# A change to a kernel

A Trainium2 kernel in raw Bass. Each change is traced through the code before it is run; then its result is given, and at the end why.

## The inputs

From the reference program:

~~~python
kernel_name = 'mk_early_fusion_d1_tok_img4096_r4_9c5c8c'
~~~

The reference program's inputs, by name, type and shape:

~~~text
x: float32 [16, 128, 64, 2]
txt: float32 [16, 77, 1024]
L0_tok_log_dt: float32 [128]
L0_tok_B: float32 [128, 64, 2]
L0_tok_inv_A_real: float32 [128, 64]
L0_tok_A_imag: float32 [128, 64]
L0_attn_Wqkv: float32 [1024, 1088]
L0_attn_Wo: float32 [1024, 1024]
L0_ffn_base_W: float32 [1024, 1024]
L0_ffn_base_b: float32 [1024]
L0_ffn_router_W: float32 [15, 1024]
L0_ffn_router_b: float32 [15]
L0_ffn_A: float32 [8, 16, 1024]
L0_ffn_B: float32 [8, 1024, 16]
L0_ffn_expert_map: int32 [15]
~~~

## The kernel

This version passes the check below. Parts that the changes do not touch are left out, as marked.

~~~python
import math
from contextlib import ExitStack
import numpy as np
import concourse.bass as bass
from concourse import mybir
F32, F32R, I32 = mybir.dt.float32, mybir.dt.float32r, mybir.dt.int32
ALU, ACT, AX = mybir.AluOpType, mybir.ActivationFunctionType, mybir.AxisListType
SEQS, CH, STATES = 16, 128, 64
TXT, DM = 77, 1024
S = CH + TXT
TOK = SEQS * S
HEADS, HD = 32, 32
KC = DM // 128
# ... lines 14 to 23 left out
PT = 2 * S
SLOTS = 9
BANKS = 3
GH = 8
UNITS = 8
TILES = [(0, 0, CH), (0, CH, TXT), (1, 0, CH), (1, CH, TXT)]
# ... lines 30 to 32 left out
NEWTON = 3
def wait_count(eng, sem, count):
    if isinstance(count, int) and count <= 0:
        return
    eng.wait_ge(sem, count)
def wait_apart(eng, sem, count, met, met_count=1):
    if isinstance(count, int):
        wait_count(eng, sem, count)
        return
    value = eng.to_reg(count)
    eng.wait_ge(met, met_count)
    eng.wait_ge(sem, value)
class Chain:
    def __init__(self, eng, sem, base=0, met=None):
        self.eng, self.sem, self.base, self.n, self.met = eng, sem, base, 0, met
    def issued(self, ins):
        self.n += 1
        ins.then_inc(self.sem, 1)
    def wait(self, apart=False):
        if apart:
            wait_apart(self.eng, self.sem, self.base + self.n, self.met)
        else:
            self.eng.wait_ge(self.sem, self.base + self.n)
# ... lines 56 to 62 left out
RSQRT_LINKS = 1 + 3 * NEWTON
def rsqrt_step(nc, k, y, v, t):
    if k == 0:
        return nc.vector.tensor_scalar(y.bitcast(I32), v.bitcast(I32), -0.5, RSQRT_GUESS, ALU.mult, ALU.add)
    if k % 3 == 1:
        return nc.vector.tensor_tensor(t, y, y, ALU.mult)
    if k % 3 == 2:
        return nc.vector.scalar_tensor_tensor(out=t, in0=t, scalar=-0.5, in1=v, op0=ALU.mult, op1=ALU.mult)
    return nc.vector.scalar_tensor_tensor(out=y, in0=t, scalar=1.5, in1=y, op0=ALU.add, op1=ALU.mult)
# ... lines 72 to 78 left out
    link(v.scalar_tensor_tensor(out=r, in0=n, scalar=-0.693359375, in1=x, op0=ALU.mult, op1=ALU.add))
    link(v.scalar_tensor_tensor(out=r, in0=n, scalar=0.693359375 - math.log(2.0), in1=r, op0=ALU.mult, op1=ALU.add))
    link(v.tensor_scalar(y, r, 1.0 / 5040, None, ALU.mult))
    for k in (6, 5, 4, 3, 2, 1):
        link(v.scalar_tensor_tensor(out=y, in0=y, scalar=1.0 / math.factorial(k), in1=r, op0=ALU.add, op1=ALU.mult))
    link(v.tensor_scalar(n.bitcast(I32), n, 2.0 ** 23, 127 * 2.0 ** 23, ALU.mult, ALU.add))
    link(v.scalar_tensor_tensor(out=y, in0=y, scalar=1.0, in1=n, op0=ALU.add, op1=ALU.mult))
def mixer_block(nc, ctx, io, W):
    def sb(name, shape, dt=F32):
        return ctx.enter_context(nc.sbuf_tensor(name, shape, dt))
    def sem(name):
        return ctx.enter_context(nc.semaphore(name))
    xre, xim = sb("xre", [128, CH, SEQS]), sb("xim", [128, CH, SEQS])
    par = sb("par", [128, 5, CH])
# ... lines 93 to 99 left out
    stage = sb("w_stage", [128, 2, DM])
# ... lines 101 to 103 left out
    w_loaded = [sem("w_loaded0"), sem("w_loaded1")]
    w_hi, w_lo = sem("w_hi"), sem("w_lo")
    chain, mag_ready = sem("mix_dve_chain"), sem("mag_ready")
# ... lines 107 to 116 left out
    PIECES = KC + 1
# ... lines 118 to 334 left out
def attention_block(nc, ctx, io, W):
    def sb(name, shape, dt=F32):
        return ctx.enter_context(nc.sbuf_tensor(name, shape, dt))
    def pb(name, shape):
        return ctx.enter_context(nc.psum_tensor(name, shape, F32))
    def sem(name):
        return ctx.enter_context(nc.semaphore(name))
    ident = W["ident"]
    wq = [W["wq_hi"][:, 0:KC * DM].rearrange("p (k m) -> p k m", k=KC), W["wq_lo"][:, 0:KC * DM].rearrange("p (k m) -> p k m", k=KC)]
    wkv = [w[:, KC * DM:(KC + 1) * DM].rearrange("p (k m) -> p k m", k=KC) for w in (W["wq_hi"], W["wq_lo"])]
    ht = sb("ht", [128, 4, DM])
    stats, mv = sb("stats", [128, 4, 2, 6]), sb("mv", [128, 4, 2])
    rstd, rtmp, veps = sb("rstd", [128, 4]), sb("rtmp", [128, 4]), sb("veps", [128, 4])
    xT = [sb("xT_hi", [128, KC, PT], F32R), sb("xT_lo", [128, KC, PT], F32R)]
    q_hi, q_lo = sb("q_hi", [128, 2, PT], F32R), sb("q_lo", [128, 2, PT], F32R)
    QR = 3 * HD + 4
# ... lines 351 to 358 left out
    PTR = sb("PTR", [128, 2, GH, S + TXT])
# ... lines 360 to 362 left out
    pt = [pb(f"pt{i}", [128, 512]) for i in range(2)]
    av = pb("av", [128, 512])
    pr = [pb(f"pr{i}", [128, 512]) for i in range(BANKS)]
    const_loaded, const_ready = sem("att_const_loaded"), sem("att_const_ready")
# ... lines 367 to 379 stand in the diff
    rows_ready = sem("rows_ready")
    wo_hi, wo_lo = sem("wo_hi"), sem("wo_lo")
# ... lines 382 to 384 left out
    Q_SLOT = [MAIN.index(("q", k)) for k in range(KC)]
    KV_SLOT = MAIN.index("kv")
    MAIN_BANK = [0, 1, 0, 1, 0, 1, 0, 1, 2]
# ... lines 388 to 394 stand in the diff
            if slot + back * SLOTS - lag in SCORE_SLOT:
                return back, SCORE_SLOT.index(slot + back * SLOTS - lag)
# ... lines 397 to 400 left out
    def wo_piece(last, slot, i, after=0):
        turn = GH * slot + i - after
        return SPLIT_AT.index(turn) if last is None and turn in SPLIT_AT else None
# ... lines 404 to 414 left out
        for slot in range(SLOTS):
# ... lines 416 to 424 left out
    with nc.Block() as block:
        @block.sync
        def _(sp):
            def load_h(p, s):
                c, t0, n = TILES[s]
                r0 = p * PT + (c * S + t0)
                sp.dma_start(ht[0:n, s, :], io["h_dram"][bass.ds(r0, n), :]).then_inc(h_loaded[s], 16)
            def stack_q(p, k):
                g, r = k // 2, k % 2
                wait_apart(sp, main_read, SLOTS * p + Q_SLOT[k] + 1, const_loaded, 32)
# ... lines 435 to 438 left out
            def store_att(p, j):
                g, b = j // 2, j % 2
                sp.wait_ge(att_copied, 8 * p + j + 1)
                dst = io["att_dram"].rearrange("(k p) t -> p k t", p=128)[:, 2 * g:2 * g + 2, bass.ds(p * PT + b * S, S)]
                sp.dma_start(dst, att[:, b, :, :]).then_inc(att_stored[b], 16)
            def load_wo(k):
                src = io["Wo"][k * 128:(k + 1) * 128, :] if k < KC else io["BT"]
# ... lines 446 to 456 stand in the diff
                    if last is None and slot == 1:
                        for k in range(4, 8):
                            sp.wait_ge(wo_lo, k - 3)
                            load_wo(k)
                    if last is None and slot == 2:
                        for q in att_stored:
                            sp.wait_ge(q, 16 * UNITS // 2)
                        for t in range(2):
                            sp.dma_start(W["at"][:, t], io["att_dram"].rearrange("(k p) t -> p k t", p=128)[:, :, t * 128:(t + 1) * 128]).then_inc(W["a_loaded"][t], 16)
# ... lines 466 to 479 left out
            for s in att_stored:
                sp.wait_ge(s, 16 * PAIRS * UNITS // 2)
# ... lines 482 to 484 left out
        def _(pe):
            def scores(p, j, i):
                g, b = j // 2, j % 2
                if i == 0:
                    for q in q_stacked:
                        pe.wait_ge(q, 16 * STACKS * (4 * p + g + 1))
                    if j == 0:
                        pe.wait_ge(main_read, SLOTS * p + KV_SLOT + 1)
                    if isinstance(p, int) and p + j == 0:
                        pe.wait_ge(rows_ready, 3)
                n = 64 * p + 8 * j + i
                wait_count(pe, scores_biased, n - 1)
                bank, q = sc[i % 2], Qs[0:QR, g % 2, i, b * S:(b + 1) * S]
                nc.tensor.matmul(bank[:, 0:CH], q[:, 0:CH], Ks[0:QR, g // 2, b, 0:CH], start=True, stop=True)
                nc.tensor.matmul(bank[0:TXT, CH:CH + S + 1], q[:, CH:S], Ks[0:QR, g // 2, b, :],
                                 start=True, stop=True).then_inc(scores_done, 1)
# ... lines 501 to 507 stand in the diff
                nc.tensor.transpose(bank[0:TXT, S:S + TXT], src[0:TXT, 2 * CH:CH + S],
# ... lines 509 to 515 stand in the diff
                for q in range(4):
                    rows = slice(32 * q, 32 * q + 32)
                    nc.tensor.matmul(o[rows, 0:2 * S], V0[:, b, :], PT0[:, j % 2, q:q + 5:4, :], start=True, stop=False)
# ... lines 519 to 522 left out
                last.then_inc(av_done, 1)
            def three(out, w, cols, i):
                for m, (a, x) in enumerate(((0, 0), (0, 1), (1, 0))):
                    last = nc.tensor.matmul(out, w[a][:, i, cols], xT[x][:, i, :], start=(i == 0 and m == 0),
# ... lines 527 to 542 stand in the diff
                for c in range(2):
                    nc.tensor.transpose(pr[VT_BANK][:, 64 * c:64 * c + HD], vT[96:128, c * S:c * S + CH], ident[96:128, 96:128])
                    last = nc.tensor.transpose(pr[VT_BANK][0:TXT, 64 * c + HD:64 * c + 2 * HD],
                                               vT[96:128, c * S + CH:(c + 1) * S], ident[96:128, 96:128])
                last.then_inc(vt_turned, 1)
            def main_step(p, slot, what, i):
                if i == 0:
# ... lines 550 to 564 stand in the diff
                else:
                    last = three(out, wq, slice(128 * what[1], 128 * what[1] + 128), i)
                if i == KC - 1:
                    last.then_inc(main_done, 1)
            def body(p, first, last):
                for slot, main, sj, tj, aj in slots(p, first, last):
                    for i in range(GH):
                        if sj is not None:
                            scores(*sj, i)
                        turning = tj if i >= 4 else aj
                        if turning is not None:
# ... lines 576 to 583 stand in the diff
            for i in range(KC):
                turn_ln(0, i)
            visit(body)(pe)
        @block.scalar
        def _(act):
            def exp_head(p, j, i):
                act.wait_ge(scores_biased, 64 * p + 8 * j + i + 1)
                for t, (rows, cols) in enumerate(((slice(0, CH), slice(0, CH)), (slice(0, TXT), slice(CH, CH + S)))):
                    at = (rows, j % 2, i // 4, t, slice(i % 4, i % 4 + 1))
                    last = nc.scalar.activation(P[rows, j % 2, i, cols], P[rows, j % 2, i, cols], ACT.Exp, scale=-1.0,
                                                bias=nmax[at], accum_out=den[at])
# ... lines 595 to 601 stand in the diff
                if what == "kv":
                    wait_count(act, scores_done, 64 * p)
                    if isinstance(p, int) and p == 0:
                        act.wait_ge(rows_ready, 2)
                    for v in range(2):
                        nc.scalar.activation(Ks[0:96, v, :, 0:S], src[0:96, 0:PT].rearrange("p (b t) -> p b t", b=2), ACT.Copy)
                    nc.scalar.activation(vT[96:128, :], src[96:128, 0:PT], ACT.Copy).then_inc(main_hi, 1)
                else:
# ... lines 610 to 632 stand in the diff
                            wait_count(act, att_stored[j % 2], 16 * (4 * q + j // 2))
                            nc.scalar.activation(att[:, j % 2].rearrange("p c t -> p (c t)"), av[:, 0:2 * S], ACT.Copy).then_inc(att_copied, 1)
            act.wait_ge(const_ready, 1)
            for i in range(KC):
                hi_ln(0, i)
# ... lines 638 to 646 stand in the diff
                        pool.wait_ge(recip_done, 16 * q + 2 * j + half + 1)
                        for t, (n, cols) in enumerate(((CH, slice(0, CH)), (TXT, slice(CH, CH + S)))):
                            w = P[0:n, j % 2, 4 * half:4 * half + 4, cols]
                            r = rden[0:n, j % 2, half, t, :].unsqueeze(2).to_broadcast((n, 4, cols.stop - cols.start))
                            lastp = nc.gpsimd.tensor_tensor(w, w, r, ALU.mult)
                        lastp.then_inc(probs_ready, 1)
            nc.gpsimd.memset(Ks[:].bitcast(F32), 0.0).then_inc(rows_ready, 1)
            pool.wait_ge(rows_ready, 1)
            pool.wait_ge(const_loaded, 32)
# ... lines 656 to 667 stand in the diff
            def bias_head(p, j, i):
                wait_apart(dve, scores_done, 64 * p + 8 * j + i + 1, const_loaded, 32)
                for t, (n, cols, m) in enumerate(((CH, slice(0, CH), slice(CH, 2 * CH)), (TXT, slice(CH, CH + S), slice(0, S)))):
# ... lines 671 to 673 left out
            def recip(p, j, half):
                dve.wait_ge(exp_done, 64 * p + 8 * j + 4 * half + 4)
                v.reciprocal(rden[:, j % 2, half], den[:, j % 2, half]).then_inc(recip_done, 1)
            def copy_turned(p, j, i):
                dve.wait_ge(transposed, 64 * p + 8 * j + i + 1)
                if i == 0:
                    wait_count(dve, av_done, 8 * p + j - 1)
# ... lines 681 to 687 stand in the diff
                if what == "kv":
                    rows = src[HD:2 * HD, 0:PT].rearrange("p (b t) -> p b t", b=2)
                    for var in range(2):
                        at = Ks[HD:2 * HD, var, :, 0:S]
                        lastv = v.tensor_tensor(at, rows, at.bitcast(F32), ALU.subtract)
                    lastv.then_inc(main_read, 1)
                else:
                    k = what[1]
                    v.scalar_tensor_tensor(out=q_lo[:, k % 2, :], in0=src[:, 0:PT], scalar=-SCALE,
                                           in1=q_hi[:, k % 2, :].bitcast(F32), op0=ALU.mult, op1=ALU.subtract).then_inc(main_read, 1)
            def copy_v(p):
                dve.wait_ge(vt_turned, p + 1)
                wait_count(dve, av_done, 8 * p)
                src = pr[VT_BANK][:, 0:128].rearrange("p (b t d) -> p b t d", b=2, t=2)
                v.tensor_copy(V0[:], src[:, :, 0, :])
                v.tensor_copy(V1[0:TXT], src[0:TXT, :, 1, :]).then_inc(vt_read, 1)
            def ln_stats(p, step, link):
                s, part = step // 3, step % 3
# ... lines 706 to 710 left out
                else:
                    link.wait(apart=True)
                    link.issued(v.bn_aggr(mv[0:n, s, :], stats[0:n, s].rearrange("p a b -> p (a b)")))
            def ln_rstd(step, link):
# ... lines 715 to 743 stand in the diff
                        if k is not None:
                            dve.wait_ge(wo_hi, k + 1)
                            v.tensor_tensor(part_of(W["wq_lo"], k), ht[:, k % 4, :], part_of(W["wq_hi"], k).bitcast(F32),
                                            ALU.subtract).then_inc(wo_lo, 1)
# ... lines 748 to 751 left out
                        if last is False:
                            turn = GH * slot + i
                            if STATS_AT <= turn < STATS_AT + 12:
                                ln_stats(p + 1, turn - STATS_AT, link)
# ... lines 756 to 766 stand in the diff
            for bank in pt:
                v.memset(bank[:, 0:S + TXT], 0.0)
            dve.wait_ge(const_loaded, 32)
            link = Chain(dve, chain, met=const_ready)
            v.memset(PTR[:, 0, 0, 0:1], 0.0).then_inc(const_ready, 1)
            for step in range(12):
                ln_stats(0, step, link)
# ... lines 774 to 780 stand in the diff
def mlp_block(nc, ctx, io, W):
    def sb(name, shape, dt=F32):
        return ctx.enter_context(nc.sbuf_tensor(name, shape, dt))
    def pb(name):
        return ctx.enter_context(nc.psum_tensor(name, [128, 512], F32))
    def sem(name):
        return ctx.enter_context(nc.semaphore(name))
# ... lines 788 to 796 stand in the diff
    def part(hi_lo, off, n, w):
# ... lines 798 to 804 stand in the diff
    aT = [sb("aT_hi", [128, 2, KC, 128], F32R), sb("aT_lo", [128, 2, KC, 128], F32R)]
    h2 = sb("h2", [128, 2, DM])
    xn = sb("xn", [128, DM])
    xT = [sb("x2T_hi", [128, KC, 128], F32R), sb("x2T_lo", [128, KC, 128], F32R)]
    stats, mv, rstd, rtmp, veps = sb("stats2", [128, 2, 6]), sb("mv2", [128, 2]), sb("rstd2", [128, 1]), sb("rtmp2", [128, 1]), sb("veps2", [128, 1])
    lg, m8, nm = sb("lg", [128, ROUTES]), sb("m8", [128, 8]), sb("nm", [128, 1])
    ex, e8, er, dn, rd = sb("ex", [128, ROUTES]), sb("e8", [128, 8]), sb("er", [128, ROUTES]), sb("dn", [128, 1]), sb("rd", [128, 1])
# ... lines 812 to 819 stand in the diff
    a_hi, a_lo, wo_done, wo_read = sem("a_hi"), sem("a_lo"), sem("wo_done"), sem("wo_read")
    x_ready, biased = sem("x2_ready"), sem("h2_biased")
# ... lines 822 to 828 stand in the diff
        size = lambda t: 128 if t < FULL else (REST if t == FULL else 0)
# ... lines 830 to 837 left out
    with nc.Block() as block:
        @block.sync
        def _(sp):
# ... lines 841 to 843 left out
            def load_att(t, par, n):
                wait_count(sp, a_lo, t - 1)
                sp.dma_start(at[:, par, :, 0:n], io["att_dram"].rearrange("(k p) t -> p k t", p=128)[:, :, bass.ds(t * 128, n)]).then_inc(a_loaded[par], 16)
            def load_res(t, par, n):
                sp.dma_start(h2[0:n, par, :], io["h_dram"][bass.ds(t * 128, n), :]).then_inc(r_loaded[par], 16)
            srcs = [io["base_WT"][k * 128:(k + 1) * 128, :] for k in range(KC)]
            srcs += [io["ARW"][:, k * KC // 2:(k + 1) * KC // 2, :] for k in range(2)]
            load_res(0, 0, 128)
# ... lines 852 to 861 stand in the diff
                if n2:
                    load_att(t + 2, par, n2)
                sp.wait_ge(out_ready, t + 1)
                sp.dma_start(io["out"][bass.ds(t * 128, n), :], h2[0:n, par, :]).then_inc(out_stored[par], 16)
# ... lines 866 to 869 left out
            sp.wait_ge(out_stored[0], 16 * ((FULL + 2) // 2))
# ... lines 871 to 883 stand in the diff
                nc.tensor.transpose(z_ps[:, 0:n], z[0:n, :], ident[0:n, 0:n]).then_inc(zT_done, 1)
            def attn_out(t, par, n, between=None):
# ... lines 886 to 891 left out
                three(wo_ps[1], n, a, wo, slice(512, 1024), KC).then_inc(wo_done, 1)
            def transpose_x(t, n):
                pe.wait_ge(x_ready, t + 1)
                wait_count(pe, xT_lo, 2 * t)
# ... lines 896 to 899 left out
            def body(t, par, half_t, n, n1, n2):
                first = isinstance(t, int) and t == 0
# ... lines 902 to 923 stand in the diff
            visit(pe, body)
        @block.scalar
        def _(act):
            def x_hi(t, n):
                for half in range(2):
                    act.wait_ge(xT_done, 2 * t + half + 1)
                    src = x_ps[half][:, :].rearrange("p (q t) -> p q t", q=4)[:, :, 0:n]
                    nc.scalar.activation(xT[0][:, 4 * half:4 * half + 4, 0:n], src, ACT.Copy).then_inc(xT_hi, 1)
            def a_split(half_t, t, par, n):
                act.wait_ge(a_loaded[par], 16 * half_t + 16)
                wait_count(act, wo_done, t - 1)
                nc.scalar.activation(aT[0][:, par, :, 0:n], at[:, par, :, 0:n], ACT.Copy).then_inc(a_hi, 1)
            def body(t, par, half_t, n, n1, n2):
# ... lines 937 to 939 left out
                nc.scalar.activation(zT[0][:, 0:n], z_ps[:, 0:n], ACT.Copy).then_inc(zT_hi, 1)
# ... lines 941 to 944 left out
            a_split(0, 0, 0, 128)
# ... lines 946 to 953 stand in the diff
        def _(pool):
            def add_bias(t, par, n):
                pool.wait_ge(x_ready, t + 1)
                nc.gpsimd.tensor_tensor(h2[0:n, par, :], h2[0:n, par, :], base_b[0:n, :], ALU.add).then_inc(biased, 1)
# ... lines 958 to 965 left out
        def _(dve):
            v = nc.vector
            def residual_ln(t, par, half_t, n, link):
# ... lines 969 to 971 left out
                v.tensor_tensor(h2[0:n, par, 512:1024], wo_ps[1][0:n, :], h2[0:n, par, 512:1024], ALU.add).then_inc(wo_read, 1)
# ... lines 973 to 979 left out
                v.tensor_scalar(xn[0:n, :], h2[0:n, par, :], mv[0:n, 0:1], rstd[0:n, 0:1], ALU.subtract, ALU.mult).then_inc(x_ready, 1)
            def att_lo(t, par, n):
                dve.wait_ge(a_hi, t + 1)
                v.tensor_tensor(aT[1][:, par, :, 0:n], at[:, par, :, 0:n], aT[0][:, par, :, 0:n].bitcast(F32), ALU.subtract).then_inc(a_lo, 1)
            def x_lo(t, n):
                for half in range(2):
                    dve.wait_ge(xT_hi, 2 * t + half + 1)
                    src = x_ps[half][:, :].rearrange("p (q t) -> p q t", q=4)[:, :, 0:n]
                    c = slice(4 * half, 4 * half + 4)
                    v.tensor_tensor(xT[1][:, c, 0:n], src, xT[0][:, c, 0:n].bitcast(F32), ALU.subtract).then_inc(xT_lo, 1)
            def router(t, n, link):
                dve.wait_ge(ar_done, t + 1)
# ... lines 992 to 994 left out
                wait_apart(dve, exp_ready, t + 1, setup)
# ... lines 996 to 1003 left out
                v.scalar_tensor_tensor(out=z[0:n].rearrange("p (e r) -> p e r", e=EXPERTS),
                                       in0=ar_ps[0:n, 0:ER].rearrange("p (e r) -> p e r", e=EXPERTS), scalar=rd[0:n, 0:1],
                                       in1=w8[0:n].unsqueeze(2).to_broadcast((n, EXPERTS, RANK)), op0=ALU.mult, op1=ALU.mult).then_inc(z_ready, 1)
            def body(t, par, half_t, n, n1, n2):
# ... lines 1008 to 1010 left out
                v.tensor_tensor(zT[1][:, 0:n], z_ps[:, 0:n], zT[0][:, 0:n].bitcast(F32), ALU.subtract).then_inc(zT_lo, 1)
                if n1:
                    residual_ln(t + 1, 1 - par, half_t + par, n1, link)
                if n2:
# ... lines 1015 to 1025 stand in the diff
            att_lo(1, 1, 128)
            dve.wait_ge(const_loaded, 48)
            first.done(v.tensor_copy(emapf[:], emap[:]))
            for e in range(EXPERTS):
                last = v.tensor_scalar(sel_map[:, e, :], emapf[:], float(e), None, ALU.is_equal)
# ... lines 1031 to 1038 stand in the diff
            visit(dve, body)
def build(nc, io):
    with ExitStack() as whole:
        W = {"ident": whole.enter_context(nc.sbuf_tensor("ident", [128, 128], F32))}
        for n in ("wq_hi", "wq_lo"):
            W[n] = whole.enter_context(nc.sbuf_tensor(n, [128, (KC + 1) * DM], F32R))
        with ExitStack() as ctx:
            mixer_block(nc, ctx, io, W)
        W["at"] = whole.enter_context(nc.sbuf_tensor("at", [128, 2, KC, 128], F32))
        W["a_loaded"] = [whole.enter_context(nc.semaphore(f"a_loaded{i}")) for i in range(2)]
# ... lines 1049 to 1052 left out
def constants():
# ... lines 1054 to 1056 left out
    hi = (((slopes.view(np.uint32) + np.uint32(0x800)) & np.uint32(0xFFFFF000))).view(f)
    lo = slopes - hi
    rows = np.zeros((4, 16 + 4 * (S + 1)), f)
    for slot in range(2):
# ... lines 1061 to 1068 left out
        both = np.stack([pos[0] if late == 0 else zero, pos[0] if late == 1 else zero])
# ... lines 1070 to 1083 left out
def kernel(**inputs):
# ... lines 1085 to 1109 left out
    for name, a in laid.items():
        a = np.ascontiguousarray(a)
        arrays[f"in_{name}"] = a
        io[name] = nc.dram_tensor(f"in_{name}", a.shape, mybir.dt.from_np(a.dtype), kind="ExternalInput").ap()
    io["h_dram"] = nc.dram_tensor("h_dram", (TOK, DM), F32, kind="Internal").ap()
    io["att_dram"] = nc.dram_tensor("att_dram", (DM, TOK), F32, kind="Internal").ap()
    io["out"] = nc.dram_tensor("out_0", (TOK, DM), F32, kind="ExternalOutput").ap()
# ... lines 1117 to 1119 left out
~~~

## The check

Each version is built for the chip and then run in the instruction-level simulator with its race detector on. The run must end, and the outputs must be finite and agree with the reference within bounds. A version can fail by a data race, a semaphore race, a deadlock, NaN or inf, wrong values, a read of memory that it has not written, or a refusal by the build. The simulator fills memory that was never written with NaN and refuses most reads of bytes that still belong to an earlier tile.

## Change 1, to the kernel above

~~~diff
--- before.py
+++ after.py
@@ -367,13 +367,14 @@
     h_loaded = [sem(f"h_loaded{i}") for i in range(4)]
     chain = sem("att_dve_chain")
     xn_ready = sem("xn_ready")
+    rstd_ready = sem("rstd_ready")
     main_done, main_hi, main_read = sem("main_done"), sem("main_hi"), sem("main_read")
     ln_turned, ln_hi, ln_read = sem("ln_turned"), sem("ln_hi"), sem("ln_read")
     vt_turned, vt_read = sem("vt_turned"), sem("vt_read")
     q_stacked = [sem("q_stacked0"), sem("q_stacked1")]
     scores_done, scores_biased, exp_done = sem("scores_done"), sem("scores_biased"), sem("exp_done")
     recip_done, probs_ready = sem("recip_done"), sem("probs_ready")
-    transposed, pT_copied = sem("transposed"), sem("pT_copied")
+    transposed, pT_copied, pT_act = sem("transposed"), sem("pT_copied"), sem("pT_act")
     av_done, att_copied = sem("av_done"), sem("att_copied")
     att_stored = [sem("att_stored0"), sem("att_stored1")]
     wo_loaded = [sem(f"wo_loaded{i}") for i in range(KC + 1)]
@@ -388,7 +389,26 @@
     VT_BANK = 2
     V_SLOT = 6
     LN_SLOT = SLOTS - 1
-    LN_HI_AFTER, LN_LO_AFTER = 1, 2
+    APPLY_SLOTS = [5, 6]
+    LN_AT, LN_BANK, FIRST_BANK = [0, 1, 3, 4, 6, 8, 10, 12], [0, 1, 0, 1, 1, 1, 1, 1], [i % BANKS for i in range(KC)]
+    def ln_chunk(slot, i, after):
+        at = (slot - LN_SLOT) % SLOTS * GH + i - after
+        return LN_AT.index(at) if at in LN_AT else None
+    def ln_pair(p, slot, first, last):
+        if slot == LN_SLOT:
+            return p + 1 if last is False else None
+        return p if not first and last is not None else None
+    def banks_of(p):
+        return FIRST_BANK if isinstance(p, int) and p == 0 else LN_BANK
+    def last_in(banks, bank):
+        return max(i for i in range(KC) if banks[i] == bank)
+    ACT_TURNS = [3, 7]
+    def wait_turned(eng, p, j, i):
+        by_act = sum(k <= i for k in ACT_TURNS)
+        if i in ACT_TURNS or i == GH - 1:
+            wait_count(eng, pT_act, len(ACT_TURNS) * (8 * p + j) + by_act)
+        if i not in ACT_TURNS or i == GH - 1:
+            wait_count(eng, pT_copied, (GH - len(ACT_TURNS)) * (8 * p + j) + i + 1 - by_act)
     SCORE_SLOT = [5, 6, 7, 8, 9, 10, 11, 12]
     def att_unit(slot, lag):
         for back in range(2):
@@ -446,11 +466,11 @@
                 sp.dma_start(ht[:, k % 4, :], src).then_inc(wo_loaded[k], 16)
             def body(p, first, last):
                 for slot, main, sj, tj, aj in slots(p, first, last):
-                    if slot == 0 and last is False:
+                    if slot == 1 and last is False:
                         sp.wait_ge(ln_turned, KC * p + KC)
                         for s in range(4):
                             load_h(p + 1, s)
-                    if slot == 0 and last is True:
+                    if slot == 1 and last is True:
                         sp.wait_ge(ln_turned, KC * p + KC)
                         for k in range(4):
                             load_wo(k)
@@ -501,7 +521,10 @@
             def turn(p, j, i):
                 if i % 4 == 0:
                     pe.wait_ge(probs_ready, 16 * p + 2 * j + i // 4 + 1)
-                wait_count(pe, pT_copied, 64 * p + 8 * j + i - 1)
+                if i >= 2:
+                    wait_turned(pe, p, j, i - 2)
+                elif not isinstance(p, int) or p + j > 0:
+                    wait_turned(pe, *((p, j - 1) if j else (p - 1, UNITS - 1)), i + GH - 2)
                 bank, src = pt[i % 2], P[:, j % 2, i, :]
                 nc.tensor.transpose(bank[:, 0:CH], src[:, 0:CH], ident[:])
                 nc.tensor.transpose(bank[:, CH:S], src[0:TXT, CH:2 * CH], ident[0:TXT, 0:TXT])
@@ -509,7 +532,7 @@
                                     ident[0:TXT, 0:TXT]).then_inc(transposed, 1)
             def values(p, j):
                 b, o = j % 2, av
-                pe.wait_ge(pT_copied, 64 * p + 8 * (j + 1))
+                wait_turned(pe, p, j, GH - 1)
                 wait_count(pe, att_copied, 8 * p + j)
                 if j == 0:
                     pe.wait_ge(vt_read, p + 1)
@@ -527,16 +550,16 @@
                                             stop=(i == KC - 1 and m == 2))
                 return last
             def turn_ln(p, i):
+                banks = banks_of(p)
                 if i == 0:
                     pe.wait_ge(xn_ready, 4 * p + 4)
-                    wait_count(pe, main_read, SLOTS * p - 2)
-                elif i == 1:
-                    wait_count(pe, main_read, SLOTS * p - 1)
+                if banks[i] in banks[:i]:
+                    pe.wait_ge(ln_read, KC * p + max(k for k in range(i) if banks[k] == banks[i]) + 1)
                 else:
-                    pe.wait_ge(ln_read, KC * p + i - 1)
+                    wait_count(pe, main_read, SLOTS * p - 2 + banks[i])
                 for s, (c, t0, n) in enumerate(TILES):
                     at = c * S + t0
-                    last = nc.tensor.transpose(pr[i % 2][:, at:at + n], ht[0:n, s, i * 128:(i + 1) * 128], ident[0:n, 0:n])
+                    last = nc.tensor.transpose(pr[banks[i]][:, at:at + n], ht[0:n, s, i * 128:(i + 1) * 128], ident[0:n, 0:n])
                 last.then_inc(ln_turned, 1)
             def turn_v(p):
                 wait_apart(pe, main_read, SLOTS * p, const_ready)
@@ -550,15 +573,15 @@
                     if slot == V_SLOT:
                         turn_v(p)
                     if slot == 0:
-                        pe.wait_ge(ln_read, KC * p + KC - 1)
+                        pe.wait_ge(ln_read, KC * p + last_in(banks_of(p), 0) + 1)
                     elif slot == 1:
                         pe.wait_ge(ln_read, KC * p + KC)
                     elif slot == SLOTS - 1:
                         pe.wait_ge(vt_read, p + 1)
                     else:
                         pe.wait_ge(main_read, SLOTS * p + slot - 1)
-                if i == KC - 1 and slot == 0:
-                    pe.wait_ge(ln_read, KC * p + KC)
+                if slot == 0 and i > last_in(banks_of(p), 0):
+                    pe.wait_ge(ln_read, KC * p + i + 1)
                 out = pr[MAIN_BANK[slot]][:, 0:PT]
                 if what == "kv":
                     last = three(out, wkv, slice(0, 128), i)
@@ -576,8 +599,9 @@
                             turn(*turning, (i + 4) % GH)
                         if main is not None:
                             main_step(p, slot, main, i)
-                        if slot == LN_SLOT and last is False:
-                            turn_ln(p + 1, i)
+                        chunk, pair = ln_chunk(slot, i, 0), ln_pair(p, slot, first, last)
+                        if chunk is not None and pair is not None:
+                            turn_ln(pair, chunk)
                         if i == 6 and aj is not None:
                             values(*aj)
             pe.wait_ge(const_ready, 1)
@@ -595,7 +619,7 @@
                 last.then_inc(exp_done, 1)
             def hi_ln(p, i):
                 act.wait_ge(ln_turned, KC * p + i + 1)
-                nc.scalar.activation(xT[0][:, i, :], pr[i % 2][:, 0:PT], ACT.Copy).then_inc(ln_hi, 1)
+                nc.scalar.activation(xT[0][:, i, :], pr[banks_of(p)[i]][:, 0:PT], ACT.Copy).then_inc(ln_hi, 1)
             def hi_part(p, slot):
                 what, src = MAIN[slot], pr[MAIN_BANK[slot]]
                 act.wait_ge(main_done, SLOTS * p + slot + 1)
@@ -610,23 +634,30 @@
                     k = what[1]
                     wait_count(act, q_stacked[k % 2], 16 * STACKS * (4 * p + k // 2))
                     nc.scalar.activation(q_hi[:, k % 2, :], src[:, 0:PT], ACT.Copy, scale=-SCALE).then_inc(main_hi, 1)
+            def copy_turned(p, j, i):
+                act.wait_ge(transposed, 64 * p + 8 * j + i + 1)
+                if i == ACT_TURNS[0]:
+                    wait_count(act, av_done, 8 * p + j - 1)
+                nc.scalar.activation(PTR[:, j % 2, i, :], pt[i % 2][:, 0:S + TXT], ACT.Copy).then_inc(pT_act, 1)
             def body(p, first, last):
                 for slot, main, sj, tj, aj in slots(p, first, last):
                     for i in range(GH):
                         if i == 0 and slot == 0 and not first:
-                            if last is not None:
-                                hi_ln(p, KC - 1)
                             hi_part(p - 1, SLOTS - 1)
                         if i == 0 and slot >= 1 and main is not None:
                             hi_part(p, slot - 1)
-                        if slot == LN_SLOT and i >= LN_HI_AFTER and last is False:
-                            hi_ln(p + 1, i - LN_HI_AFTER)
+                        chunk, pair = ln_chunk(slot, i, 1), ln_pair(p, slot, first, last)
+                        if chunk is not None and pair is not None:
+                            hi_ln(pair, chunk)
                         if sj is not None:
                             exp_head(*sj, i)
                         k = wo_piece(last, slot, i)
                         if k is not None:
                             act.wait_ge(wo_loaded[k], 16)
                             nc.scalar.activation(part_of(W["wq_hi"], k), ht[:, k % 4, :], ACT.Copy).then_inc(wo_hi, 1)
+                        turning = tj if i >= 4 else aj
+                        if turning is not None and (i + 4) % GH in ACT_TURNS:
+                            copy_turned(*turning, (i + 4) % GH)
                         if i == 6 and aj is not None:
                             q, j = aj
                             act.wait_ge(av_done, 8 * q + j + 1)
@@ -638,9 +669,18 @@
             visit(body)(act)
         @block.gpsimd
         def _(pool):
+            def ln_apply(p, s):
+                n = TILES[s][2]
+                if s == 0:
+                    wait_apart(pool, rstd_ready, p + 1, rows_ready, 3)
+                nc.gpsimd.tensor_scalar(ht[0:n, s, :], ht[0:n, s, :], mv[0:n, s, 0:1], rstd[0:n, s:s + 1],
+                                        ALU.subtract, ALU.mult).then_inc(xn_ready, 1)
             def body(p, first, last):
                 for slot, main, sj, tj, aj in slots(p, first, last):
                     for unit, half in ((tj, 1), (sj, 0)):
+                        if half == 0 and last is False and slot in APPLY_SLOTS:
+                            for s in range(2):
+                                ln_apply(p + 1, 2 * APPLY_SLOTS.index(slot) + s)
                         if unit is None:
                             continue
                         q, j = unit
@@ -656,12 +696,12 @@
             nc.gpsimd.tensor_copy(Ks[96:100], crow[96:100, 16:16 + 4 * (S + 1)].rearrange("p (v b t) -> p v b t", v=2, b=2)).then_inc(rows_ready, 1)
             nc.gpsimd.tensor_copy(Qs[96:100].rearrange("p s h t -> p (s h) t"),
                                   crow[96:100, 0:16].unsqueeze(2).to_broadcast((4, 16, PT))).then_inc(rows_ready, 1)
+            pool.wait_ge(rows_ready, 3)
             visit(body)(pool)
         RECIP_AT = (5, 2)
         LO_AT, KV_LO_AT = 1, 3
-        STATS_AT, RSTD_RATE = 12, 1
-        APPLY_AT, APPLY_EVERY = 36, 1
-        CHAINS = 8 + 4 + 1 + RSQRT_LINKS
+        STATS_AT, RSTD_RATE = 14, 1
+        CHAINS = 8 + 4 + RSQRT_LINKS
         @block.vector
         def _(dve):
             v = nc.vector
@@ -681,7 +721,7 @@
                 v.tensor_copy(PTR[:, j % 2, i, :], pt[i % 2][:, 0:S + TXT]).then_inc(pT_copied, 1)
             def lo_ln(p, i):
                 dve.wait_ge(ln_hi, KC * p + i + 1)
-                v.tensor_tensor(xT[1][:, i, :], pr[i % 2][:, 0:PT], xT[0][:, i, :].bitcast(F32), ALU.subtract).then_inc(ln_read, 1)
+                v.tensor_tensor(xT[1][:, i, :], pr[banks_of(p)[i]][:, 0:PT], xT[0][:, i, :].bitcast(F32), ALU.subtract).then_inc(ln_read, 1)
             def lo_part(p, slot):
                 what, src = MAIN[slot], pr[MAIN_BANK[slot]]
                 dve.wait_ge(main_hi, SLOTS * p + slot + 1)
@@ -715,29 +755,29 @@
                 link.wait()
                 if step == 0:
                     link.issued(v.tensor_scalar(veps[:], mv[:, :, 1], EPS, None, ALU.add))
+                elif step < RSQRT_LINKS:
+                    link.issued(rsqrt_step(nc, step - 1, rstd[:], veps[:], rtmp[:]))
                 else:
-                    link.issued(rsqrt_step(nc, step - 1, rstd[:], veps[:], rtmp[:]))
-            def ln_apply(p, s, link):
+                    rsqrt_step(nc, step - 1, rstd[:], veps[:], rtmp[:]).then_inc(rstd_ready, 1)
+            def ln_apply(s):
                 n = TILES[s][2]
                 if s == 0:
-                    link.wait()
+                    dve.wait_ge(rstd_ready, 1)
                 v.tensor_scalar(ht[0:n, s, :], ht[0:n, s, :], mv[0:n, s, 0:1], rstd[0:n, s:s + 1],
                                 ALU.subtract, ALU.mult).then_inc(xn_ready, 1)
             def body(p, first, last):
                 link = Chain(dve, chain, CHAINS * (p + 1) if last is False else 0, const_ready)
                 for slot, main, sj, tj, aj in slots(p, first, last):
                     for i in range(GH):
+                        chunk, pair = ln_chunk(slot, i, 2), ln_pair(p, slot, first, last)
+                        if chunk is not None and pair is not None:
+                            lo_ln(pair, chunk)
                         if sj is not None:
                             bias_head(*sj, i)
-                        ln_at = GH * slot + i - LN_LO_AFTER
-                        if not first and last is not None and 0 <= ln_at + GH - KC + LN_LO_AFTER < LN_LO_AFTER:
-                            lo_ln(p, ln_at + GH)
                         if i == LO_AT and slot == 0 and not first:
                             lo_part(p - 1, SLOTS - 1)
                         if i == (KV_LO_AT if MAIN[slot - 1] == "kv" else LO_AT) and slot >= 1 and main is not None:
                             lo_part(p, slot - 1)
-                        if slot == LN_SLOT and i >= LN_LO_AFTER and last is False:
-                            lo_ln(p + 1, i - LN_LO_AFTER)
                         if i == 2 and slot == V_SLOT and main is not None:
                             copy_v(p)
                         k = wo_piece(last, slot, i, LO_AFTER)
@@ -756,11 +796,8 @@
                             for step in range(RSQRT_LINKS + 1):
                                 if turn == STATS_AT + 12 + step // RSTD_RATE:
                                     ln_rstd(step, link)
-                            for s in range(4):
-                                if turn == APPLY_AT + APPLY_EVERY * s:
-                                    ln_apply(p + 1, s, link)
                         turning = tj if i >= 4 else aj
-                        if turning is not None:
+                        if turning is not None and (i + 4) % GH not in ACT_TURNS:
                             copy_turned(*turning, (i + 4) % GH)
             v.memset(den[:], 1.0)
             v.memset(mv[:], 1.0)
@@ -774,7 +811,7 @@
             for step in range(RSQRT_LINKS + 1):
                 ln_rstd(step, link)
             for s in range(4):
-                ln_apply(0, s, link)
+                ln_apply(s)
             for i in range(KC):
                 lo_ln(0, i)
             visit(body)(dve)
@@ -788,9 +825,14 @@
     ident = W["ident"]
     ARW = 144
     PIECES = KC + 2
-    SIZES = [DM] * KC + [KC * ARW // 2] * 2
-    OFFS = [sum(SIZES[:k]) for k in range(PIECES + 1)]
-    w_hi, w_lo = sb("w2_hi", [128, OFFS[-1]], F32R), sb("w2_lo", [128, OFFS[-1]], F32R)
+    COLS = ARW + DM
+    CHUNKS = [(0, 390), (390, 780), (780, COLS)]
+    w_hi, w_lo = sb("w2_hi", [128, KC, COLS], F32R), sb("w2_lo", [128, KC, COLS], F32R)
+    def w2_part(w, k):
+        if k < KC:
+            return w[:, k, ARW:COLS]
+        half = (k - KC) * KC // 2
+        return w[:, half:half + KC // 2, 0:ARW]
     RING = 3
     RESIDUAL_AFTER = 4
     stage = sb("w2_stage", [128, RING, DM])
@@ -798,7 +840,11 @@
         return [t[:, off:off + n * w].rearrange("p (k m) -> p k m", k=n) for t in hi_lo]
     early = (W["wq_hi"], W["wq_lo"])
     wo, wB = part(early, 0, KC, DM), part(early, KC * DM, 1, DM)
-    wb, war = part((w_hi, w_lo), 0, KC, DM), part((w_hi, w_lo), OFFS[KC], KC, ARW)
+    w2 = (w_hi, w_lo)
+    def staged(k):
+        if k < KC:
+            return stage[:, k % RING, 0:DM]
+        return stage[:, k % RING, 0:KC * ARW // 2].rearrange("p (k m) -> p k m", m=ARW)
     base_b, rout_b = sb("base_b", [128, DM]), sb("rout_b", [128, ROUTES])
     emap, emapf, sel_map = sb("emap", [128, ROUTES], I32), sb("emapf", [128, ROUTES]), sb("sel_map", [128, EXPERTS, ROUTES])
     at, a_loaded = W["at"], W["a_loaded"]
@@ -812,8 +858,9 @@
     w8 = sb("w8", [128, EXPERTS])
     z, wsel = xn[:, 0:ER], xn[:, ER:ER + EXPERTS * ROUTES].rearrange("p (e r) -> p e r", e=EXPERTS)
     zT = [sb("zT_hi", [128, 128], F32R), sb("zT_lo", [128, 128], F32R)]
-    wo_ps, x_ps, base_ps = [pb("wo0"), pb("wo1")], [pb("x0"), pb("x1")], [pb("b0"), pb("b1")]
-    ar_ps, z_ps = pb("ar"), pb("zp")
+    wo_ps, x_ps, base_ps = [pb("wo0"), pb("wo1")], [pb("x0"), pb("x1")], [pb(f"b{i}") for i in range(len(CHUNKS))]
+    ar_ps, z_ps = base_ps[0], pb("zp")
+    OUT_AT = [(max(lo, ARW) - lo, slice(max(lo, ARW) - ARW, hi - ARW)) for lo, hi in CHUNKS]
     const_loaded, w_loaded = sem("mlp_const_loaded"), [sem(f"w2_loaded{i}") for i in range(RING)]
     hi_split, lo_split = sem("w2_hi_done"), sem("w2_lo_done")
     r_loaded = [sem("r_loaded0"), sem("r_loaded1")]
@@ -822,7 +869,7 @@
     xT_done, xT_hi, xT_lo = sem("x2T_done"), sem("x2T_hi_done"), sem("x2T_lo_done")
     ar_done, logits_ready, exp_ready, z_ready = sem("ar_done"), sem("logits_ready"), sem("router_exp"), sem("z_ready")
     zT_done, zT_hi, zT_lo = sem("zT_done"), sem("zT_hi_done"), sem("zT_lo_done")
-    base_done, out_ready, setup, chain = sem("base_done"), sem("out_ready"), sem("mlp_setup"), sem("mlp_chain")
+    base_done, first_read, out_ready, setup, chain = sem("base_done"), sem("b0_read"), sem("out_ready"), sem("mlp_setup"), sem("mlp_chain")
     out_stored = [sem("out_stored0"), sem("out_stored1")]
     LAST = FULL
     def visit(eng, body):
@@ -852,10 +899,7 @@
             for k in range(PIECES):
                 if k >= RING:
                     sp.wait_ge(lo_split, k - RING + 1)
-                dst = stage[:, k % RING, 0:SIZES[k]]
-                if len(srcs[k].shape) == 3:
-                    dst = dst.rearrange("p (k m) -> p k m", m=ARW)
-                sp.dma_start(dst, srcs[k]).then_inc(w_loaded[k % RING], 16)
+                sp.dma_start(staged(k), srcs[k]).then_inc(w_loaded[k % RING], 16)
                 if k == 3:
                     load_res(1, 1, 128)
             def body(t, par, half_t, n, n1, n2):
@@ -871,13 +915,14 @@
             sp.wait_ge(out_stored[1], 16 * ((FULL + 1) // 2))
         @block.tensor
         def _(pe):
-            def three(bank, n, lhs, w, cols, K, start=True, stop=True, between=None):
+            def three(bank, n, lhs, w, cols, K, start=True, stop=True, between=None, reopen=False):
                 for k in range(K):
                     if k == K // 2 and between is not None:
                         between()
                     for m, (a, b) in enumerate(((0, 0), (0, 1), (1, 0))):
                         last = nc.tensor.matmul(bank[0:n, 0:cols.stop - cols.start], lhs[a][:, k, 0:n], w[b][:, k, cols],
-                                                start=(start and k == 0 and m == 0), stop=(stop and k == K - 1 and m == 2))
+                                                start=(start and k == 0 and m == 0), stop=(stop and k == K - 1 and m == 2),
+                                                skip_group_check=reopen)
                 return last
             def turn_z(t, n):
                 pe.wait_ge(z_ready, t + 1)
@@ -902,22 +947,21 @@
                 pe.wait_ge(xT_lo, 2 * t + 1)
                 if first:
                     pe.wait_ge(lo_split, PIECES)
-                wait_count(pe, z_ready, t)
-                three(ar_ps, n, xT, war, slice(0, ARW), KC, between=lambda: pe.wait_ge(xT_lo, 2 * t + 2)).then_inc(ar_done, 1)
+                wait_count(pe, first_read, t)
+                three(base_ps[0], n, xT, w2, slice(*CHUNKS[0]), KC, between=lambda: pe.wait_ge(xT_lo, 2 * t + 2)).then_inc(ar_done, 1)
                 if n1 and not first:
                     attn_out(t + 1, 1 - par, n1, between=lambda: turn_z(t, n))
                 wait_count(pe, out_ready, t)
-                three(base_ps[0], n, xT, wb, slice(0, 512), KC, stop=False)
+                three(base_ps[1], n, xT, w2, slice(*CHUNKS[1]), KC, stop=False)
                 if first or not n1:
                     turn_z(t, n)
-                three(base_ps[1], n, xT, wb, slice(512, 1024), KC, stop=False)
+                three(base_ps[2], n, xT, w2, slice(*CHUNKS[2]), KC, stop=False)
                 if n1:
                     transpose_x(t + 1, n1)
                 pe.wait_ge(zT_lo, t + 1)
                 zz = [q[:, 0:n].unsqueeze(1) for q in zT]
-                for half in range(2):
-                    last = three(base_ps[half], n, zz, wB, slice(512 * half, 512 * half + 512), 1, start=False)
-                last.then_inc(base_done, 1)
+                for i, (bank, (at_col, cols)) in enumerate(zip(base_ps, OUT_AT)):
+                    three(bank[:, at_col:at_col + cols.stop - cols.start], n, zz, wB, cols, 1, start=False, reopen=(i == 0)).then_inc(base_done, 1)
             attn_out(0, 0, 128)
             attn_out(1, 1, 128)
             transpose_x(0, 128)
@@ -946,8 +990,7 @@
             a_split(0, 1, 1, 128)
             for k in range(PIECES):
                 act.wait_ge(w_loaded[k % RING], 16 * (k // RING + 1))
-                o = slice(OFFS[k], OFFS[k + 1])
-                nc.scalar.activation(w_hi[:, o], stage[:, k % RING, 0:SIZES[k]], ACT.Copy).then_inc(hi_split, 1)
+                nc.scalar.activation(w2_part(w_hi, k), staged(k), ACT.Copy).then_inc(hi_split, 1)
             x_hi(0, 128)
             visit(act, body)
         @block.gpsimd
@@ -1015,11 +1058,12 @@
                     att_lo(t + 2, par, n2)
                 if n1:
                     x_lo(t + 1, n1)
-                dve.wait_ge(base_done, t + 1)
                 dve.wait_ge(biased, t + 1)
-                for half in range(2):
-                    c = slice(512 * half, 512 * half + 512)
-                    last = v.tensor_tensor(h2[0:n, par, c], base_ps[half][0:n, :], h2[0:n, par, c], ALU.add)
+                for i, (bank, (at_col, cols)) in enumerate(zip(base_ps, OUT_AT)):
+                    dve.wait_ge(base_done, 3 * t + i + 1)
+                    last = v.tensor_tensor(h2[0:n, par, cols], bank[0:n, at_col:at_col + cols.stop - cols.start], h2[0:n, par, cols], ALU.add)
+                    if i == 0:
+                        last.then_inc(first_read, 1)
                 last.then_inc(out_ready, 1)
             first = Chain(dve, setup)
             att_lo(0, 0, 128)
@@ -1031,8 +1075,7 @@
             first.done(last)
             for k in range(PIECES):
                 dve.wait_ge(hi_split, k + 1)
-                o = slice(OFFS[k], OFFS[k + 1])
-                v.tensor_tensor(w_lo[:, o], stage[:, k % RING, 0:SIZES[k]], w_hi[:, o].bitcast(F32), ALU.subtract).then_inc(lo_split, 1)
+                v.tensor_tensor(w2_part(w_lo, k), staged(k), w2_part(w_hi, k).bitcast(F32), ALU.subtract).then_inc(lo_split, 1)
                 if k == RESIDUAL_AFTER:
                     residual_ln(0, 0, 0, 128, Chain(dve, chain))
             x_lo(0, 128)
~~~

### Trace

1. Hunks in order.
- Semaphores `rstd_ready` and `pT_act` are added.
- LN helpers appear: `LN_AT` spreads eight chunks over slot 8 and the next slot 0, `LN_BANK`/`FIRST_BANK` choose `pr` banks, and `wait_turned` splits the turn counts.
- SP moves its `ln_turned` wait and the `ht` reloads to slot 1.
- PE: `turn` and `values` use `wait_turned`; `turn_ln` and `main_step` get new `ln_read`/`main_read` counts.
- ACT copies heads 3 and 7 from `pt` to `PTR`.
- Pool normalises `ht` for later pairs; DVE loses that work and one chain link, and `STATS_AT` goes to 14.
- MLP: weights become `[128, KC, 1168]`, output chunks are 390/390/388 in three banks, `ar_ps` is bank 0's head, and `first_read` is added.

2. Turn counts. `pT_act` gets 2 per unit and `pT_copied` gets 6. `wait_turned(…, 1)`: by_act 0, copied 2. For 3: act 1. For 4: copied 5-1=4 (heads 0,1,2,4). For 7: act 2 and copied 6. Heads 0 and 1 of a unit wait for the previous unit's 6 and 7, that is copied 6, then act 2 with copied 6. The same `pt[i % 2]` bank is thus always drained before PE writes it. The first unit is skipped by `p + j > 0`, where nothing was read yet.

3. Is `PTR` overwritten by ACT too early? Head 3 waits `av_done, 8 * p + j - 1`, so unit j-2's values are done; head 7 follows on ACT. `values` waits both counters at 7. Rows of `pt` beyond TXT in columns S:S+TXT come from the DVE memsets, placed before the `const_ready` increment, which PE and ACT both wait for.

4. DVE no longer waits `transposed` for heads 3 and 7. Could `bias_head` overwrite P under PE? For head 7 of unit j+2 DVE waits `scores_done`, and PE issues those scores after turn 7 of unit j; MATMULs complete in program order, as the Trainium skill's TensorE page states. That covers the pair boundary: unit 7 is turned at slot 5 i=3 and unit 1's head 7 is scored at slot 6 i=7.

5. LN schedule. PE positions 0,1,3,4,6 fall in slot 8; 8,10,12 fall in slot 0 at i=0,2,4. ACT is one later, DVE two later; the latest is 14, slot 0 i=6. `ln_pair` gives p+1 in slot 8 and p in slot 0, so chunk 4's DVE half (position 8) lands in slot 0 i=0 with the right pair.

6. Banks. Chunk 0 waits `main_read` 9p-2 (slot 6, bank 0), chunk 1 waits 9p-1 (slot 7, bank 1). Chunk 2 waits `ln_read` +1, chunk 3 +2, chunk 4 +4, chunks 5, 6, 7 +5, +6, +7. Slot 8's main uses bank 2. Slot 0's main on bank 0 waits `ln_read` 8p+3, after chunk 2, bank 0's last; i=3..7 wait i+1. Slot 1 on bank 1 waits 8p+8. With `FIRST_BANK`, chunk 6 is bank 0's last, so 7, and i=7 waits 8.

7. Deadlock? PE slot 0 i=7 needs chunk 7's read: PE issues it at i=4, ACT at i=5, DVE at i=6 before `bias_head(6)`. Everything before on DVE needs PE scores only up to i=5. PE i=6 needs chunk 6, read on DVE at i=4. Chunk 4 at PE slot 8 i=6 needs chunk 3, DVE i=6 top. Chunk 1 at slot 8 i=1 needs slot 7's `main_read`, made at i=1 if slot 7 is not kv; the MAIN list is left out. The removed code waited on the same value at the same place, so the change adds no dependence there.

8. Does `hi_ln` overwrite `xT` while slot 8 still reads it? Chunk k is transposed at a position ≥ k, after `main_step(p, 8, k)` on PE; `ln_turned` then implies that matmul is complete.

9. ACT deadlock with its new copies: at i=7 it copies head 3, PE's turn at i=7; at i=3 head 7, PE's turn at i=3. PE needs head 3 at the next i=1 and head 7 at i=5, both later. `values` at i=6 comes before ACT's own `av_done` wait at i=6, and its head 7 copy was at i=3.

10. Rstd chain. Issued links: 8+4 stats, veps, rsqrt k=0..8, giving 22 = `CHAINS` with RSQRT_LINKS=10. Step 10 waits 22 and raises `rstd_ready`. Turns run 14..25 and 26..36, ending at slot 4 i=4; Pool waits at slot 5. Pair 0 gives 1, and `ln_apply(p + 1)` asks p+2.

11. Pool operands: `ht`, `mv`, `rstd` all in SBUF, two fp32 `[n,1]` scalars, so no PSUM access. The final DVE step follows the aggregates and bn reads through `link.wait()`. `xn_ready` reaches 4p+4 only when all four Pool instructions finished. Can DVE rewrite `mv` for the next pair under Pool? Next loads follow `ln_turned` 8p+8, which follows `xn_ready`. DVE's own wait on `h_loaded` sits in left-out lines, but the stats must read the reloaded `ht`.

12. SP at slot 1 waits for `ln_turned` finished at PE slot 0 i=4. Left at slot 0 it would have sat nearer; stats at slot 1 i=6 follow the loads. Last pair: `load_wo` uses the same wait.

13. MLP weights: 8×1168 = 9344 elements, equal to the old 8192+1152. `w2_part` for k=8 gives rows 0..3 and k=9 rows 4..7, columns 0..143; `staged` matches at 576 columns. Banks: wo 2, x 2, b 3, zp 1 = 8.

14. `OUT_AT`: (144, 0:246), (0, 246:636), (0, 636:1024); widths 246, 390, 388 fit. Bank 0's group starts with its bits cleared, writes 390 columns, stops, and is reopened with start=False on 144:390. Could another start clear those bits? Nothing else starts in bank 0 until the next tile, so the bits stay set and the addition holds. `skip_group_check` is passed for that bank alone.

15. Bank 0 conflict: DVE reads the `ar` columns before `z_ready`; PE's reopened matmul waits `zT_lo`, which follows. The next tile waits `first_read` t, the last DVE read of bank 0. Banks 1 and 2 wait `out_ready` t. DVE waits 3t+1, 3t+2, 3t+3 against three increments per tile.

16. `xT` of the MLP: all three chunk matmuls precede `transpose_x(t + 1)`, so ACT cannot overwrite early. The removed `z_ready` wait is covered by `first_read`, later on the same DVE queue.

17. Nothing failed. The riskiest new access is the reopened accumulation in bank 0 beside DVE reads, closed by `pe.wait_ge(zT_lo, t + 1)` and `wait_count(pe, first_read, t)`; next is the Pool rewrite of `ht`, closed by the `rstd_ready` wait. The forecast is a pass, with some doubt left for the group check and the lines left out.

Verdict before the run: it passes the check (chance of passing: 82 in 100).

### Result

The version passed the check. It also gave the right result on a Trainium2 chip.

## Why change 1 passed

A near version failed with a data race:

~~~text
RaceCondition: Serialization hazard (Pool instruction with Q7 core 0 reading SBUF partitions 96-111 then Pool instruction with Q7 core 6 reading SBUF partitions 96-111): the earlier instruction is Pool instruction #33 and engine Pool is only synchronized with Pool instructions through #32 when the current instruction issues; two Q7 cores both reading, or both writing, the same 16 SBUF partitions at the same time can corrupt data and hang the Pool engine (seen on trn2 hardware). Make the Pool engine wait for the earlier instruction's completion before it issues the current one.
Earlier instruction:
[cut]
~~~

From that version to this one:

~~~diff
--- before.py
+++ after.py
@@ -673,5 +673,5 @@
                 n = TILES[s][2]
                 if s == 0:
-                    pool.wait_ge(rstd_ready, p + 1)
+                    wait_apart(pool, rstd_ready, p + 1, rows_ready, 3)
                 nc.gpsimd.tensor_scalar(ht[0:n, s, :], ht[0:n, s, :], mv[0:n, s, 0:1], rstd[0:n, s:s + 1],
                                         ALU.subtract, ALU.mult).then_inc(xn_ready, 1)
@@ -697,4 +697,5 @@
             nc.gpsimd.tensor_copy(Qs[96:100].rearrange("p s h t -> p (s h) t"),
                                   crow[96:100, 0:16].unsqueeze(2).to_broadcast((4, 16, PT))).then_inc(rows_ready, 1)
+            pool.wait_ge(rows_ready, 3)
             visit(body)(pool)
         RECIP_AT = (5, 2)
~~~

The easiest place to break was Pool's first full-width instruction after setup. The copy into `Qs[96:100]` starts at partition 96, so its Q7 core 0 serves partitions 96-111. `ln_apply` with s = 0 starts at partition 0 with n = CH = 128, so core 6 serves those partitions. Pool program order does not keep the cores apart.

The near version's message states the deciding rule: two cores reading the same 16 partitions need a wait for the earlier instruction's completion. The Trainium skill's GPSIMD page agrees that consecutive Pool instructions are no barrier between cores. The message names instruction #33, with synchronisation through #32; the pair is likely the `Qs` copy and that `ln_apply`.

There `ln_apply` waited only on `rstd_ready`, a DVE signal that does not depend on the third `rows_ready` increment. The line that closes it is `pool.wait_ge(rows_ready, 3)` before `visit(body)(pool)`. The `wait_apart` edit waits for `rows_ready` only when p is a register; for an integer p it is still just the `rstd_ready` wait.

Before change 1 the first multiply followed `recip_done`, which followed `exp_done`, `scores_biased`, `scores_done` and PE's `pe.wait_ge(rows_ready, 3)`. Placing `ln_apply` ahead of that multiply bypassed this chain.

The trace in hindsight. The forecast was right, but the trace never reached the main risk. Step 1 omits the added `rows_ready` wait, and step 11 checks Pool operands and DVE ordering without comparing start partitions 96 and 0. Step 17 is incomplete where it calls the Pool rewrite "closed by the `rstd_ready` wait": the near version had that wait and raced, and `rows_ready` at 3 closes that collision of the Q7 cores.

The counts recomputed hold: 22 chain links, turns 26 to 36, 9344 weight elements, 8 banks, widths 246, 390 and 388. Step 4's slot for unit 7 and step 15's `ar` reads rest partly on left-out lines. The pass settles the group-check doubt on the reopened bank, and the chip run gave the right result.

To carry over. When a change puts a new Pool instruction ahead of the one whose wait ordered earlier Pool work, compare start partitions with the preceding Pool instructions. If different Q7 cores serve the same 16 partitions, look for a Pool wait on the earlier one's completion.
